# A change to a kernel

A Trainium2 kernel in Tile for eight cores. Each change is traced through the code before it is run; then its result is given, and at the end why.

## The inputs

From the reference program:

~~~python
kernel_name = 'mk_vit_tower_d1_tok_img1024_r4_202159'
~~~

The reference program's inputs, by name, type and shape, before any split over the cores:

~~~text
x: bfloat16 [64, 3, 96, 96]
L0_tok_ln1_g: bfloat16 [768]
L0_tok_ln1_b: bfloat16 [768]
L0_tok_W_proj: bfloat16 [768, 256]
L0_tok_b_proj: bfloat16 [256]
L0_tok_ln2_g: bfloat16 [256]
L0_tok_ln2_b: bfloat16 [256]
L0_tok_cls_token: bfloat16 [1, 1, 256]
L0_tok_pos_emb: bfloat16 [1, 37, 256]
L0_attn_Wq: bfloat16 [256, 256]
L0_attn_bq: bfloat16 [256]
L0_attn_Wk: bfloat16 [256, 256]
L0_attn_bk: bfloat16 [256]
L0_attn_Wv: bfloat16 [256, 256]
L0_attn_bv: bfloat16 [256]
L0_ffn_router_w: bfloat16 [256, 8]
L0_ffn_router_b: bfloat16 [8]
L0_ffn_w1: bfloat16 [8, 256, 1024]
L0_ffn_b1: bfloat16 [8, 1024]
L0_ffn_w2: bfloat16 [8, 1024, 256]
L0_ffn_b2: bfloat16 [8, 256]
L0_ffn_ln_g: bfloat16 [256]
L0_ffn_ln_b: bfloat16 [256]
~~~

## The kernel

This version passes the check below. Parts that the changes do not touch are left out, as marked.

~~~python
from concourse import mybir
import concourse.bass as bass
BF = mybir.dt.bfloat16
F16 = mybir.dt.float16
F32 = mybir.dt.float32
U32 = mybir.dt.uint32
AF = mybir.ActivationFunctionType
ALU = mybir.AluOpType
AX = mybir.AxisListType
ALLC = ("core_a", "core_b", "hbm")
G = [list(range(8))]
NT = 296
TW = [111, 111, 74]
TO = [0, 111, 222]
CAP = 444
EPS = 1e-5
def input_shard_spec():
    return {
        "x": (ALLC, None, None, None),
        "L0_ffn_w1": (ALLC, None, None),
        "L0_ffn_b1": (ALLC, None),
        "L0_ffn_w2": (ALLC, None, None),
        "L0_ffn_b2": (ALLC, None),
    }
def kernel(tc, ins, outs):
    nc = tc.nc
    V, S, P, T = nc.vector, nc.scalar, nc.gpsimd, nc.tensor
    out = outs[0]
    ins = {k: v[(slice(None),) * len(v.shape)] for k, v in ins.items()}
    ydr = nc.dram_tensor("ydr", [8 * NT, 256], BF)
    osrc = nc.dram_tensor("osrc", [8 * NT, 256], BF)
    with tc.sbuf_pool(name="cst", bufs=1) as cp, tc.sbuf_pool(name="wk", bufs=1) as wk, \
            tc.sbuf_pool(name="sm", bufs=1) as sm:
        xs = [cp.tile([96, 768], BF, name=f"xs{c}") for c in range(3)]
        W = cp.tile([128, 2, 3, 256], BF, name="W")
        gb = cp.tile([128, 2, 2, 3], BF, name="gb")
        rows = cp.tile([1, 4, 256], BF, name="rows")
        Wq = cp.tile([128, 2, 256], BF, name="Wq")
        Wk = cp.tile([128, 2, 256], BF, name="Wk")
        Wv = cp.tile([128, 2, 256], BF, name="Wv")
        bq = cp.tile([128, 2], BF, name="bq")
        bc = cp.tile([128, 6, 256], BF, name="bc")
        pos = cp.tile([111, 256], BF, name="pos")
        rw = cp.tile([128, 2, 8], BF, name="rw")
        rbb = cp.tile([128, 8], BF, name="rbb")
        w1 = cp.tile([128, 2, 1024], BF, name="w1")
        w2 = cp.tile([128, 8, 256], BF, name="w2")
        b1n = cp.tile([8, 128], BF, name="b1n")
        onesb = cp.tile([128, 512], BF, name="onesb")
        idb = cp.tile([128, 128], BF, name="idb")
        idh = cp.tile([128, 128], F16, name="idh")
        idf = cp.tile([128, 128], F32, name="idf")
        zc = cp.tile([128, 1], F32, name="zc")
        PT = wk.tile([128, 6, NT], BF, name="PT")
        SQ = wk.tile([128, 6, NT], BF, name="SQ")
        xw = [wk.tile([96, 6, 128], BF, name=f"xw{c}") for c in range(3)]
        epst = cp.tile([128, 1], F32, name="epst")
        mb = cp.tile([128, 1], F32, name="mb")
        mnc = cp.tile([128, 1], F32, name="mnc")
        mcl = cp.tile([128, 1], F32, name="mcl")
        zm = cp.tile([111, 111], BF, name="zm")
        amask = cp.tile([111, 111], BF, name="amask")
        g6 = cp.tile([128, 6], F32, name="g6")
        whi = [wk.tile([128, 257], BF, name=f"whi{c}") for c in range(6)]
        wlo = [wk.tile([128, 256], BF, name=f"wlo{c}") for c in range(6)]
        csB = cp.tile([128, 256], F32, name="csB")
        cc = cp.tile([128, 256], F32, name="cc")
        pb = cp.tile([111, 256], F32, name="pb")
        M = cp.tile([128, 2, 256], F16, name="M")
        ucol = cp.tile([128, 2], F32, name="ucol")
        WvT = cp.tile([128, 2, 256], BF, name="WvT")
        rws = cp.tile([128, 8], F32, name="rws")
        rwc = cp.tile([128, 2, 8], F32, name="rwc")
        b1T = cp.tile([128, 8], F32, name="b1T")
        psA = tc.psum_pool(name="psA", bufs=2)
        pa = psA.__enter__()
        def bank(shape, dt=F32, tag="b"):
            return pa.tile(shape, dt, tag=tag, name="bk")
        def warm(pool_tile, n):
            for _ in range(n):
                T.matmul(pool_tile, onesb[:, 0:128], onesb[:], start=True, stop=True)
        xin = ins["x"]
        sy = nc.sync
        KO = (0, 3, 1, 4, 2, 5)
        Wf = W[:].rearrange("p h c e -> p (h c) e")
        gcol = gb[:].rearrange("p a h c -> p a (h c)")
        def xload(eng, c):
            eng.dma_start(out=xs[c][:], in_=xin[:, c, :, :].rearrange("b (q i) w -> b q (i w)", i=8))
        def col(name, j):
            return ins[name].rearrange("(h p c) -> p h c", h=2, c=3)
        with tc.manual_schedule(engines={mybir.EngineType.PE, mybir.EngineType.Activation, mybir.EngineType.DVE,
# ... lines 92 to 127 left out
            pps = []
            def reorder(c):
                V.tensor_copy(xw[c][:].rearrange("p w (i j) -> p w i j", i=8),
                              xs[c][:].rearrange("p (i w j) -> p w i j", i=8, w=6))
            def transp(c):
                pp = bank([128, 6, 96], BF, tag=("c0", "c1", "c0")[c])
                for w in range(6):
                    T.transpose(pp[:, w, :], xw[c][:, w, :], idb[0:96, 0:96])
                pps.append(pp)
            def patch(c, s):
                src = pps[c][:].rearrange("p w (b h s) -> p s b h w", b=8, s=2)[:, s]
                dst = PT[:, s * 3 + c, :].rearrange("p (b n) -> p b n", b=8)[:, :, 1:37].rearrange("p b (h w) -> p b h w", h=6)
                if s == 0:
                    V.tensor_copy(dst, src)
                else:
                    S.copy(dst, src)
            def mkhi(q):
                V.tensor_scalar(whi[q][:, 0:256], Wf[:, q, :], g6[:, q:q + 1], None, ALU.mult)
            def mklo(q):
                V.scalar_tensor_tensor(wlo[q][:], Wf[:, q, :], g6[:, q:q + 1], whi[q][:, 0:256], ALU.mult, ALU.subtract)
            reorder(0)
            transp(0)
            warm(wb[:], 2)
            V.tensor_copy(idh[:], idb[:])
            patch(0, 0)
            patch(0, 1)
# ... lines 154 to 170 left out
            for q in (2, 5):
                wc = wk.tile([128, 256], F32, name=f"wc{q}")
                S.mul(wc[:], Wf[:, q, :], g6[:, q:q + 1])
                P.tensor_tensor(wlo[q][:], wc[:], whi[q][:, 0:256], ALU.subtract)
            for q in (0, 3, 1, 4):
                S.activation(SQ[:, q, :], PT[:, q, :], AF.Square)
            for q in (2, 5):
                P.tensor_tensor(SQ[:, q, :], PT[:, q, :], PT[:, q, :], ALU.mult)
            aps = []
            def proj(t):
                n, o = TW[t], TO[t]
                ap_ = bank([111, 260], tag=f"c{t}")
                for i, q in enumerate(KO):
                    T.matmul(ap_[0:n, 0:257], PT[:, q, o:o + n], whi[q][:], start=(i == 0), stop=False)
                for i, q in enumerate(KO):
                    T.matmul(ap_[0:n, 0:256], PT[:, q, o:o + n], wlo[q][:], start=False, stop=(i == 5))
                for i, q in enumerate(KO):
                    T.matmul(ap_[0:n, 258:259], SQ[:, q, o:o + n], onesb[:, 0:1], start=(i == 0), stop=(i == 5))
                aps.append(ap_)
            csp = bank([128, 2, 256])
            for k in range(6):
                T.matmul(csp[:, 0, :], gcol[:, 0, k:k + 1].to_broadcast([128, 128]), Wf[:, k, :], start=(k == 0), stop=(k == 5))
            S.mul(csB[:], csp[:, 0, :], -1.0 / 768.0)
            proj(0)
            ccp = bank([128, 256])
            for k in range(6):
                T.matmul(ccp[:], gcol[:, 1, k:k + 1].to_broadcast([128, 128]), Wf[:, k, :], start=(k == 0), stop=False)
            T.matmul(ccp[:], onesb[0:1, 0:128], rows[:, 0, :], start=False, stop=True)
            S.copy(cc[:], ccp[:])
            proj(1)
            proj(2)
            mp = bank([128, 2, 256])
            for i in range(2):
                for q in range(2):
                    T.matmul(mp[:, i, :], Wq[:, q, i * 128:(i + 1) * 128], Wk[:, q, :], start=(q == 0), stop=(q == 1))
            up = bank([128, 2])
            for j in range(2):
                for q in range(2):
                    T.matmul(up[:, j:j + 1], Wk[:, q, j * 128:(j + 1) * 128], bq[:, q:q + 1], start=(q == 0), stop=(q == 1))
            P.dma_start(out=rbb[:], in_=ins["L0_ffn_router_b"].partition_broadcast(128))
            P.dma_start(out=bc[:, 5, :], in_=ins["L0_attn_bv"].partition_broadcast(128))
            V.tensor_scalar(mnc[:], mb[:], -1.0, None, ALU.is_gt)
            V.tensor_scalar(mcl[:], mb[:], -1.0, None, ALU.is_lt)
            pb1 = cp.tile([111, 256], F32, name="pb1")
            pb2 = cp.tile([111, 256], F32, name="pb2")
            P.tensor_scalar(pb1[:], bc[0:111, 1, :], mnc[0:111, :], None, ALU.mult)
            P.tensor_scalar(pb2[:], bc[0:111, 4, :], mcl[0:111, :], None, ALU.mult)
            P.tensor_tensor(pb1[:], pb1[:], pos[:], ALU.add)
            P.tensor_tensor(pb[:], pb1[:], pb2[:], ALU.add)
            P.memset(zm[:], 0.0)
            P.affine_select(amask[:], zm[:], [[-37, 3], [0, 37]], ALU.is_ge, -1e30, base=0, channel_multiplier=1)
            P.affine_select(amask[:], amask[:], [[37, 3], [0, 37]], ALU.is_ge, -1e30, base=36, channel_multiplier=-1)
            P.affine_select(amask[:], amask[:], [[-1, 111]], ALU.not_equal, -1e30, base=0, channel_multiplier=1)
        V.tensor_copy(idf[:], idb[:])
        def attn_prep():
            S.copy(M[:], mp[:])
            S.mul(ucol[:], up[:], 1.0 / 256.0)
            vp = bank([128, 2, 256], BF)
            for j in range(2):
                for q in range(2):
                    T.transpose(vp[:, j, q * 128:(q + 1) * 128], Wv[:, q, j * 128:(j + 1) * 128], idb[:])
            S.copy(WvT[:], vp[:])
        def router_prep():
            rwp = bank([128, 8])
            for j in range(2):
                T.matmul(rwp[:], onesb[:, 0:128], rw[:, j, :], start=(j == 0), stop=(j == 1))
            V.tensor_scalar(rws[:], rwp[:], 1.0 / 256.0, None, ALU.mult)
            for j in range(2):
                V.tensor_tensor(rwc[:, j, :], rw[:, j, :], rws[:], ALU.subtract)
            b1p = bank([128, 8], BF)
            T.transpose(b1p[:], b1n[:], idb[0:8, 0:8])
            V.tensor_copy(b1T[:], b1p[:])
        h2 = [wk.tile([111, 256], F32, name=f"h2{t}") for t in range(3)]
        hb = [wk.tile([111, 256], F32, name=f"hb{t}") for t in range(3)]
        y = [wk.tile([111, 256], BF, name=f"y{t}") for t in range(3)]
        lg = sm.tile([111, 3, 8], F32, name="lg")
        V.memset(lg[:], 0.0)
        m8 = sm.tile([111, 3, 8], F32, name="m8")
        V.memset(m8[:], 0.0)
        xnT = [wk.tile([128, 2, 111], F16, name=f"xnT{t}") for t in range(3)]
        tT = [wk.tile([128, 2, 111], F16, name=f"tT{t}") for t in range(3)]
        def rstd(dst, var, n, mbias=None):
            l = sm.tile([111, 1], F32, tag="lnv", bufs=8, name="lnv")
            S.activation(l[0:n, :], var, AF.Ln, bias=epst[0:n, :])
            S.activation(dst, l[0:n, :], AF.Exp, scale=-0.5, bias=(mbias if mbias is not None else 0.0))
        def chain(t):
            n, o = TW[t], TO[t]
            ap_ = aps[t]
            ms = sm.tile([111, 4], F32, tag="ms", bufs=3, name="ms")
            V.tensor_scalar(ms[0:n, 0:1], ap_[0:n, 256:257], ap_[0:n, 256:257], 1.0 / 768.0 / 768.0, ALU.mult, ALU.mult)
            V.scalar_tensor_tensor(ms[0:n, 1:2], ap_[0:n, 258:259], 1.0 / 768.0, ms[0:n, 0:1], ALU.mult, ALU.subtract)
            rstd(ms[0:n, 2:3], ms[0:n, 1:2], n)
            t1 = wk.tile([111, 256], F32, tag="t1", bufs=3, name="t1")
            V.scalar_tensor_tensor(t1[0:n, :], csB[0:n, :], ap_[0:n, 256:257], ap_[0:n, 0:256], ALU.mult, ALU.add)
            yield
            z = wk.tile([111, 256], F32, tag="z", bufs=3, name="z")
            V.scalar_tensor_tensor(z[0:n, :], t1[0:n, :], ms[0:n, 2:3], cc[0:n, :], ALU.mult, ALU.add)
            st = sm.tile([111, 6], F32, tag="st", bufs=6, name="st")
            mv = sm.tile([111, 3], F32, tag="mv", bufs=9, name="mv")
            V.bn_stats(st[0:n, :], z[0:n, :])
            V.bn_aggr(mv[0:n, 0:2], st[0:n, :])
            rstd(mv[0:n, 2:3], mv[0:n, 1:2], n, mb[0:n, :])
            u = wk.tile([111, 256], F32, tag="u", bufs=3, name="u")
            V.scalar_tensor_tensor(u[0:n, :], z[0:n, :], mv[0:n, 0:1], bc[0:n, 0, :], ALU.subtract, ALU.mult)
            yield
            h = wk.tile([111, 256], F32, tag="h", bufs=3, name="h")
            V.scalar_tensor_tensor(h[0:n, :], u[0:n, :], mv[0:n, 2:3], pb[0:n, :], ALU.mult, ALU.add)
            st2 = sm.tile([111, 6], F32, tag="st", bufs=6, name="st2")
            mv2 = sm.tile([111, 3], F32, tag="mv", bufs=9, name="mv2")
            V.bn_stats(st2[0:n, :], h[0:n, :])
            V.bn_aggr(mv2[0:n, 0:2], st2[0:n, :])
            rstd(mv2[0:n, 2:3], mv2[0:n, 1:2], n)
            hv = wk.tile([111, 256], F32, tag="hv", bufs=3, name="hv")
            P.tensor_tensor(hv[0:n, :], h[0:n, :], bc[0:n, 5, :], ALU.add)
            yield
            xn = wk.tile([111, 256], F16, tag="xn", bufs=3, name="xn")
            V.tensor_scalar(xn[0:n, :], h[0:n, :], mv2[0:n, 0:1], mv2[0:n, 2:3], ALU.subtract, ALU.mult)
            xp = bank([128, 2, 112], F16, tag=f'c{t}')
            for j in range(2):
                T.transpose(xp[:, j, 0:n], xn[0:n, j * 128:(j + 1) * 128], idh[0:n, 0:n])
            S.copy(xnT[t][:, :, 0:n], xp[:, :, 0:n])
            yield
            tp = bank([128, 2, 111], tag=f'c{t}')
            for j in range(2):
                for i in range(2):
                    T.matmul(tp[:, j, 0:n], M[:, i, j * 128:(j + 1) * 128], xnT[t][:, i, 0:n], start=(i == 0), stop=(i == 1))
                S.activation(tT[t][:, j, 0:n], tp[:, j, 0:n], AF.Identity, scale=1.0 / 256.0, bias=ucol[:, j:j + 1])
            yield
            scp = bank([111, 111], tag=f'c{t}')
            for i in range(2):
                T.matmul(scp[0:n, 0:n], tT[t][:, i, 0:n], xnT[t][:, i, 0:n], start=(i == 0), stop=False)
            T.matmul(scp[0:n, 0:n], idb[0:n, 0:n], amask[0:n, 0:n], start=False, stop=True)
            vps = bank([111, 256], tag=f'c{t}')
            for i in range(2):
                T.matmul(vps[0:n, :], xnT[t][:, i, 0:n], WvT[:, i, :], start=(i == 0), stop=(i == 1))
            ex = sm.tile([111, 3], F32, tag="ex", bufs=3, name="ex")
            V.tensor_reduce(ex[0:n, 0:1], scp[0:n, 0:n], AX.X, ALU.max, negate=True)
            p = wk.tile([111, 111], F16, tag="p", bufs=3, name="p")
            S.activation(p[0:n, 0:n], scp[0:n, 0:n], AF.Exp, bias=ex[0:n, 0:1], accum_out=ex[0:n, 1:2])
            v = wk.tile([111, 256], F16, tag="v", bufs=3, name="v")
            S.copy(v[0:n, :], vps[0:n, :])
            V.reciprocal(ex[0:n, 2:3], ex[0:n, 1:2])
            yield
            ptp = bank([111, 111], F16, tag=f'c{t}')
            T.transpose(ptp[0:n, 0:n], p[0:n, 0:n], idh[0:n, 0:n])
            pT = wk.tile([111, 111], F16, tag="pT", bufs=3, name="pT")
            V.tensor_copy(pT[0:n, 0:n], ptp[0:n, 0:n])
            ops = bank([111, 256], tag=f'c{t}')
            T.matmul(ops[0:n, :], pT[0:n, 0:n], v[0:n, :], start=True, stop=True)
            V.scalar_tensor_tensor(h2[t][0:n, :], ops[0:n, :], ex[0:n, 2:3], hv[0:n, :], ALU.mult, ALU.add)
            yield
            hp = bank([128, 256], tag=f'c{t}')
            hpv = hp[:, 0:222].rearrange("p (j n) -> p j n", j=2)
            for j in range(2):
                T.transpose(hpv[:, j, 0:n], h2[t][0:n, j * 128:(j + 1) * 128], idf[0:n, 0:n])
            st3 = sm.tile([111, 6], F32, tag="st", bufs=6, name="st3")
            mv3 = sm.tile([111, 3], F32, tag="mv", bufs=9, name="mv3")
            V.bn_stats(st3[0:n, :], h2[t][0:n, :])
            V.bn_aggr(mv3[0:n, 0:2], st3[0:n, :])
            h2T = wk.tile([128, 2, 111], F32, tag="h2T", bufs=3, name="h2T")
            S.copy(h2T[:, :, 0:n], hpv[:, :, 0:n])
            rstd(mv3[0:n, 2:3], mv3[0:n, 1:2], n)
            yield
            lp = bank([111, 8], tag=f'c{t}')
            for j in range(2):
                T.matmul(lp[0:n, :], h2T[:, j, 0:n], rwc[:, j, :], start=(j == 0), stop=(j == 1))
            V.scalar_tensor_tensor(lg[0:n, t, :], lp[0:n, :], mv3[0:n, 2:3], rbb[0:n, :], ALU.mult, ALU.add)
            V.max(m8[0:n, t, :], lg[0:n, t, :])
            yield
            nm = sm.tile([111, 1], F32, tag="nm", bufs=3, name="nm")
            V.scalar_tensor_tensor(nm[0:n, :], mv3[0:n, 0:1], -1.0, mv3[0:n, 2:3], ALU.mult, ALU.mult)
            S.activation(y[t][0:n, :], h2[t][0:n, :], AF.Identity, bias=nm[0:n, :], scale=mv3[0:n, 2:3])
        for t in range(3):
            for step, _ in enumerate(chain(t)):
                if t == 0 and step == 2:
                    attn_prep()
                if t == 0 and step == 5:
                    router_prep()
        s12 = sm.tile([111, 3, 1], F32, name="s12")
        V.tensor_tensor(s12[:], m8[:, :, 0:1], m8[:, :, 1:2], ALU.add)
        d = sm.tile([111, 3, 8], F32, name="d")
        V.scalar_tensor_tensor(d[:], lg[:], 2.0, s12[:].to_broadcast([111, 3, 8]), ALU.mult, ALU.subtract)
        e1 = sm.tile([111, 3, 8], F32, name="e1")
        S.activation(e1[:], d[:], AF.Exp, scale=-1.0)
        mk = sm.tile([111, 3, 8], F32, name="mk")
        V.tensor_tensor(mk[:], lg[:], m8[:, :, 1:2].to_broadcast([111, 3, 8]), ALU.is_ge)
        V.tensor_scalar(e1[:], e1[:], 1.0, None, ALU.add)
        V.reciprocal(e1[:], e1[:])
        gt = sm.tile([111, 3, 8], F32, name="gt")
        V.tensor_tensor(gt[:], e1[:], mk[:], ALU.mult)
        GH = sm.tile([111, 3, 8, 2], F16, name="GH")
        V.tensor_copy(GH[:, :, :, 0:1], gt[:].unsqueeze(3))
        V.tensor_tensor(GH[:, :, :, 1:2], gt[:].unsqueeze(3), GH[:, :, :, 0:1], ALU.subtract)
        gp = bank([16, 3, 112], F16)
        for t in range(3):
            n, o = TW[t], TO[t]
            T.transpose(gp[:, t, 0:n], GH[0:n, t, :, :].rearrange("p e h -> p (e h)"), idh[0:n, 0:n])
        XS = sm.tile([16, NT], F16, name="XS")
        V.tensor_copy(XS[:, 0:222].rearrange("p (t n) -> p t n", t=2), gp[:, 0:2, 0:111])
        V.tensor_copy(XS[:, 222:296], gp[:, 2, 0:74])
        X = sm.tile([16, NT], F16, name="X")
        with tc.collective(replica_groups=G, shared_outs=[ydr[:, :], X[:]], sems=4) as cc1:
            yv = ydr[:, :].rearrange("(R n) f -> R n f", R=8)
            ii = []
            i1 = cc1.remote_dma_broadcast_einops(X[:], XS[:], remote_sem=cc1.sems[0], rearrange="R (S a) f -> S (R a) f")
            for t in range(3):
                n, o = TW[t], TO[t]
                ii.append(cc1.remote_dma_broadcast_einops(yv[:, o:o + n, :], y[t][0:n, :], remote_sem=cc1.sems[1 + t], repeat="R p f -> S R p f"))
            cc1.wait_inc(cc1.sems[0], i1, acquire=[X[:]])
            for t in range(3):
                cc1.wait_inc(cc1.sems[1 + t], ii[t], acquire=[ydr[:, :]])
        psA.__exit__(None, None, None)
        on16 = cp.tile([16, 2, 4, 32], F16, name="on16")
        P.memset(on16[:], 1.0)
        sel = cp.tile([16, 2, 128], F16, name="sel")
# ... lines 386 to 388 left out
        SS = [2.0 ** -5, 2.0 ** -10, 2.0 ** -15, 2.0 ** -20]
        DL = 2.0 ** -24
        selF = cp.tile([128, 32], F32, name="selF")
        selJ = cp.tile([128, 2, 32], F16, name="selJ")
        V.tensor_reduce(selF[:], idf[:].rearrange("p (q j) -> p j q", q=4), AX.X, ALU.add)
        V.tensor_copy(selJ[:, 0, :], selF[:])
        V.tensor_scalar(selJ[:, 1, :], selF[:], 0.5, None, ALU.mult)
        jrow = cp.tile([128, 32], F32, name="jrow")
        P.iota(jrow[:], [[1, 32]], base=0, channel_multiplier=0, allow_small_or_imprecise_dtypes=True)
        jj = cp.tile([128, 32], F32, name="jj")
        V.tensor_tensor(jj[:], selF[:], jrow[:], ALU.mult)
        pidx = cp.tile([128, 1], F32, name="pidx")
        V.tensor_reduce(pidx[:], jj[:], AX.X, ALU.add)
        TC = cp.tile([128, 5], F32, name="TC")
        V.tensor_scalar(TC[:, 0:1], pidx[:], SS[0], DL, ALU.mult, ALU.add)
        for r in range(1, 4):
            V.tensor_scalar(TC[:, r:r + 1], pidx[:], SS[r], DL + SS[r] - SS[0], ALU.mult, ALU.add)
        V.memset(TC[:, 4:5], DL + SS[3] - SS[0])
        U = cp.tile([111, 111], BF, name="U")
        P.affine_select(U[:], onesb[0:111, 0:111], [[1, 111]], ALU.is_gt, 0.0, base=0, channel_multiplier=-1)
        io = cp.tile([111, 111, 12], F16, name="io")
        P.iota(io[:], [[1, 111], [0, 12]], base=0, channel_multiplier=0, allow_small_or_imprecise_dtypes=True)
        thr3 = cp.tile([111, 3], F32, name="thr3")
        P.iota(thr3[:], [[111, 3]], base=111, channel_multiplier=0, allow_small_or_imprecise_dtypes=True)
        val = cp.tile([111, 24, 3], F32, name="val")
        P.iota(val[:, :, 0:1].rearrange("p (t r) o -> p t r o", t=3), [[3, 3], [8, 8], [0, 1]], base=0, channel_multiplier=0, allow_small_or_imprecise_dtypes=True)
        P.iota(val[:, :, 1:2], [[0, 24], [0, 1]], base=0, channel_multiplier=1, allow_small_or_imprecise_dtypes=True)
        zt = cp.tile([128, 592], BF, name="zt")
# ... lines 417 to 420 left out
        xt = sm.tile([111, 3, 8, 2], F16, name="xt")
        P.memset(xt[:], 0.0)
        V2 = sm.tile([111, 24], F32, name="V2")
        offs = sm.tile([111, 25], F32, name="offs")
        V.memset(offs[:], 0.0)
        z24 = cp.tile([111, 24], F32, name="z24")
        V.memset(z24[:], 0.0)
        ge = sm.tile([111, 24, 5], F32, name="ge")
# ... lines 429 to 433 left out
        with tc.psum_pool(name="psV", bufs=1) as pv, tc.psum_pool(name="psW", bufs=3) as pw:
            VA = pv.tile([128, 512], F32, name="VA")
            VB = pv.tile([128, 512], F32, name="VB")
            for i in range(2):
                T.matmul((VA, VB)[i][:, 0:NT], sel[:, i, :], X[:], start=True, stop=True)
            xtp = pw.tile([111, 3, 16], F16, tag="w", name="xtp")
# ... lines 440 to 442 left out
            jA = wk.tile([128, NT], BF, name="jA")
            jB = wk.tile([128, NT], BF, name="jB")
            jC = wk.tile([128, 32], BF, name="jC")
            thr = TC[:, 0:1]
            bs = TC
            for r in range(4):
                cnt = sm.tile([128, 2], F16, tag="cnt", bufs=2, name="cnt")
# ... lines 450 to 452 left out
                cps = pw.tile([128, 32], F32, tag="w", name="cps")
                for i in range(2):
                    T.matmul(cps[:], cnt[:, i:i + 1].to_broadcast([128, 128]), selJ[:, i, :], start=(i == 0), stop=(i == 1))
                nf = sm.tile([128, 1], F32, tag="nf", bufs=2, name="nf")
                V.tensor_scalar(jC[:], cps[:], 8 * NT - 4 * NT / 2 - CAP - 0.6, 0.0, ALU.is_lt, ALU.add, accum_out=nf[:])
                nb = sm.tile([128, 5], F32, tag="nb", bufs=2, name="nb")
# ... lines 459 to 466 left out
            mm = sm.tile([111, 24], BF, name="mm")
            V.tensor_scalar(mm[:], V2[:], thr[0:111, :], None, ALU.is_gt)
            ep = pw.tile([111, 2, 24], F32, tag="w", name="ep")
            T.matmul(ep[:, 0, :], onesb[0:111, 0:111], mm[:], start=True, stop=True)
            T.matmul(ep[:, 1, :], U[:], mm[:], start=True, stop=True)
            vm = sm.tile([111, 24, 3], F32, name="vm")
            P.tensor_tensor(vm[:], val[:], mm[:].unsqueeze(2).to_broadcast([111, 24, 3]), ALU.mult)
            V.tensor_tensor_scan(offs[:, 1:25], ep[:, 0, :], z24[:], 0.0, ALU.add, ALU.add)
            slot = sm.tile([111, 24], F32, name="slot")
            V.tensor_tensor(slot[:], offs[:, 0:24], ep[:, 1, :], ALU.add)
            V.tensor_tensor(ge[:, :, 1:4], slot[:].unsqueeze(2).to_broadcast([111, 24, 3]), thr3[:].unsqueeze(1).to_broadcast([111, 24, 3]), ALU.is_ge)
            his = sm.tile([111, 24], F32, name="his")
            V.tensor_reduce(his[:], ge[:, :, 1:4], AX.X, ALU.add)
            lo = sm.tile([111, 24], F16, name="lo")
            V.scalar_tensor_tensor(lo[:], his[:], -111.0, slot[:], ALU.mult, ALU.add)
            B = sm.tile([111, 24, 4], F32, name="B")
            P.tensor_tensor(B[:], ge[:, :, 0:4], ge[:, :, 1:5], ALU.subtract)
            D = sm.tile([111, 24, 4, 3], F16, name="D")
            P.tensor_tensor(D[:], B[:].unsqueeze(3).to_broadcast([111, 24, 4, 3]), vm[:].unsqueeze(2).to_broadcast([111, 24, 4, 3]), ALU.mult)
            A = [wk.tile([111, 111, 12], F16, name=f"A{i}") for i in range(2)]
            for i in range(2):
                V.tensor_tensor(A[i][:], io[:], lo[:, i * 12:(i + 1) * 12].unsqueeze(1).to_broadcast([111, 111, 12]), ALU.is_equal)
            rp = pw.tile([12, 111], F32, tag="w", name="rp")
            for c in range(24):
                T.matmul(rp[:], D[:, c, :, :].rearrange("p k v -> p (k v)"), A[c // 12][:, :, c % 12], start=(c == 0), stop=(c == 23))
            Rt = sm.tile([12, 111], F16, name="Rt")
            V.tensor_copy(Rt[:], rp[:])
            rq = pw.tile([111, 12], F16, tag="w", name="rq")
            T.transpose(rq[:], Rt[:], idh[0:12, 0:12])
            R = sm.tile([111, 4, 3], F32, name="R")
            V.tensor_copy(R[:].rearrange("p k v -> p (k v)"), rq[:])
            gidx = sm.tile([111, 4], U32, name="gidx")
            V.scalar_tensor_tensor(gidx[:].unsqueeze(2), R[:, :, 0:1], 37.0, R[:, :, 1:2], ALU.mult, ALU.add)
            emp = sm.tile([111, 4], F32, name="emp")
            V.tensor_scalar(emp[:].unsqueeze(2), R[:, :, 2:3], 0.0, 100000.0, ALU.is_le, ALU.mult)
            sidx = sm.tile([111, 4], U32, name="sidx")
            V.tensor_tensor(sidx[:], gidx[:], emp[:], ALU.add)
        recv = [wk.tile([111, 8, 256], BF, name=f"recv{t}") for t in range(3)]
        with tc.psum_pool(name="psE", bufs=2) as pe, tc.psum_pool(name="psO", bufs=1) as po, tc.psum_pool(name="psH", bufs=4) as ph:
            oo2 = [po.tile([111, 2, 256], F32, name=f"oo{k}") for k in range(2)]
            oo = [oo2[k // 2][:, k % 2, :] for k in range(4)]
            xg = []
            for k in range(4):
                g = wk.tile([111, 256], BF, name=f"xg{k}")
# ... lines 511 to 514 left out
            hTs = [wk.tile([128, 8, 222], BF, name=f"hT{hf}") for hf in range(2)]
            with tc.manual_schedule(engines={mybir.EngineType.PE}):
                for k in range(2):
                    T.matmul(oo2[k][:], onesb[0:1, 0:111], rows[:, 2, :].unsqueeze(1).to_broadcast([1, 2, 256]), start=True, stop=False)
                wb2 = ph.tile([128, 512], F32, tag="h", name="wb2")
                warm(wb2[:], 8)
                def ffn2(g):
                    hf, jh = g // 8, g % 8
                    for kk in range(2):
                        T.matmul(oo[hf * 2 + kk], hTs[hf][:, jh, kk * 111:(kk + 1) * 111], w2[:, jh, :], start=False, stop=(jh == 7 and kk == 1))
                xinTs = []
                def xpose(hf):
                    xinT = wk.tile([128, 2, 222], BF, tag="xinT", bufs=2, name="xinT")
                    for kk in range(2):
                        k = hf * 2 + kk
                        tp = pe.tile([128, 2, 112], BF, tag="tp", name="tp")
                        for j in range(2):
                            T.transpose(tp[:, j, 0:111], xg[k][:, j * 128:(j + 1) * 128], idb[0:111, 0:111])
                        V.tensor_copy(xinT[:, :, kk * 111:(kk + 1) * 111], tp[:, :, 0:111])
                    xinTs.append(xinT)
                xpose(0)
                for g in range(16):
# ... lines 537 to 539 left out
                    hps = ph.tile([128, 512], F32, tag="h", name="hps")
# ... lines 541 to 547 left out
            for hf in range(2):
                for kk in range(2):
                    k = hf * 2 + kk
                    oe = wk.tile([111, 256], BF, tag="oe", bufs=4, name="oe")
# ... lines 552 to 566 left out
        tc.add_manual_dep(pre.ins, gelu.ins.name, mybir.DependencyInfo(mybir.DependencyClass.NoSync, mybir.DependencyReason.DATA), reason="table after the last gelu")
        res = [wk.tile([111, 256], BF, name=f"res{t}") for t in range(3)]
        fin = [wk.tile([111, 8, 256], BF, name=f"fin{t}") for t in range(3)]
        with tc.psum_pool(name="psF", bufs=1) as pf:
            wb3 = pf.tile([128, 512], F32, name="wb3")
            warm(wb3[:], 10)
            for t in range(3):
                n = TW[t]
                fp = pf.tile([111, 256], F32, name=f"fp{t}")
                for r in range(8):
                    T.matmul(fp[0:n, :], idb[0:n, 0:n], recv[t][0:n, r, :], start=(r == 0), stop=(r == 7))
                st4 = sm.tile([111, 6], F32, tag="st", bufs=6, name="st4")
                mv4 = sm.tile([111, 3], F32, tag="mv", bufs=9, name="mv4")
# ... lines 580 to 582 left out
                u4 = wk.tile([111, 256], F32, tag="u", bufs=3, name="u4")
# ... lines 584 to 597 left out
~~~

## The check

Each version is built for the chip and then run in the instruction-level simulator with its race detector on. The run must end, and the outputs must be finite and agree with the reference within bounds. A version can fail by a data race, a semaphore race, a deadlock, NaN or inf, wrong values, a read of memory that it has not written, or a refusal by the build. The simulator fills memory that was never written with NaN and refuses most reads of bytes that still belong to an earlier tile. Tile gives a tile its slot at its first write; tiles of one tag take their slots in the order in which the code first writes them, while other ready work may be reordered; a deadlock over slots is found when the kernel is built. The race detector takes semaphore waits and drains, with what follows from them, as order. Queue order serves between TensorE's matmuls and transposes, except in the row-tile case below; on another engine it does not order a compute instruction's write after an earlier compute instruction's read, whatever the distance. It also counts as data races, when nothing orders them, two engines on one PSUM bank and 32-partition quadrant, reads included; two matmuls from different row tiles of one tiling mode into one bank and quadrant; and two Pool instructions in which different Q7 cores both read or both write the same 16 partitions, the cores being counted from each operand's start partition. A wait on an engine's compute instruction covers its earlier compute instructions. Most reads of SBUF or PSUM bytes last written under another tensor's name are refused, padding included.

## Change 1, to the kernel above

~~~diff
--- before.py
+++ after.py
@@ -192,21 +192,6 @@
                 T.matmul(csp[:, 0, :], gcol[:, 0, k:k + 1].to_broadcast([128, 128]), Wf[:, k, :], start=(k == 0), stop=(k == 5))
             S.mul(csB[:], csp[:, 0, :], -1.0 / 768.0)
             proj(0)
-            ccp = bank([128, 256])
-            for k in range(6):
-                T.matmul(ccp[:], gcol[:, 1, k:k + 1].to_broadcast([128, 128]), Wf[:, k, :], start=(k == 0), stop=False)
-            T.matmul(ccp[:], onesb[0:1, 0:128], rows[:, 0, :], start=False, stop=True)
-            S.copy(cc[:], ccp[:])
-            proj(1)
-            proj(2)
-            mp = bank([128, 2, 256])
-            for i in range(2):
-                for q in range(2):
-                    T.matmul(mp[:, i, :], Wq[:, q, i * 128:(i + 1) * 128], Wk[:, q, :], start=(q == 0), stop=(q == 1))
-            up = bank([128, 2])
-            for j in range(2):
-                for q in range(2):
-                    T.matmul(up[:, j:j + 1], Wk[:, q, j * 128:(j + 1) * 128], bq[:, q:q + 1], start=(q == 0), stop=(q == 1))
             P.dma_start(out=rbb[:], in_=ins["L0_ffn_router_b"].partition_broadcast(128))
             P.dma_start(out=bc[:, 5, :], in_=ins["L0_attn_bv"].partition_broadcast(128))
             V.tensor_scalar(mnc[:], mb[:], -1.0, None, ALU.is_gt)
@@ -222,24 +207,6 @@
             P.affine_select(amask[:], amask[:], [[37, 3], [0, 37]], ALU.is_ge, -1e30, base=36, channel_multiplier=-1)
             P.affine_select(amask[:], amask[:], [[-1, 111]], ALU.not_equal, -1e30, base=0, channel_multiplier=1)
         V.tensor_copy(idf[:], idb[:])
-        def attn_prep():
-            S.copy(M[:], mp[:])
-            S.mul(ucol[:], up[:], 1.0 / 256.0)
-            vp = bank([128, 2, 256], BF)
-            for j in range(2):
-                for q in range(2):
-                    T.transpose(vp[:, j, q * 128:(q + 1) * 128], Wv[:, q, j * 128:(j + 1) * 128], idb[:])
-            S.copy(WvT[:], vp[:])
-        def router_prep():
-            rwp = bank([128, 8])
-            for j in range(2):
-                T.matmul(rwp[:], onesb[:, 0:128], rw[:, j, :], start=(j == 0), stop=(j == 1))
-            V.tensor_scalar(rws[:], rwp[:], 1.0 / 256.0, None, ALU.mult)
-            for j in range(2):
-                V.tensor_tensor(rwc[:, j, :], rw[:, j, :], rws[:], ALU.subtract)
-            b1p = bank([128, 8], BF)
-            T.transpose(b1p[:], b1n[:], idb[0:8, 0:8])
-            V.tensor_copy(b1T[:], b1p[:])
         h2 = [wk.tile([111, 256], F32, name=f"h2{t}") for t in range(3)]
         hb = [wk.tile([111, 256], F32, name=f"hb{t}") for t in range(3)]
         y = [wk.tile([111, 256], BF, name=f"y{t}") for t in range(3)]
@@ -253,99 +220,190 @@
             l = sm.tile([111, 1], F32, tag="lnv", bufs=8, name="lnv")
             S.activation(l[0:n, :], var, AF.Ln, bias=epst[0:n, :])
             S.activation(dst, l[0:n, :], AF.Exp, scale=-0.5, bias=(mbias if mbias is not None else 0.0))
+        ops, order = {}, []
+        def add(name, eng, dur, deps, fn):
+            ops[name] = (eng, dur, deps, fn)
+            order.append(name)
         def chain(t):
             n, o = TW[t], TO[t]
-            ap_ = aps[t]
-            ms = sm.tile([111, 4], F32, tag="ms", bufs=3, name="ms")
-            V.tensor_scalar(ms[0:n, 0:1], ap_[0:n, 256:257], ap_[0:n, 256:257], 1.0 / 768.0 / 768.0, ALU.mult, ALU.mult)
-            V.scalar_tensor_tensor(ms[0:n, 1:2], ap_[0:n, 258:259], 1.0 / 768.0, ms[0:n, 0:1], ALU.mult, ALU.subtract)
-            rstd(ms[0:n, 2:3], ms[0:n, 1:2], n)
-            t1 = wk.tile([111, 256], F32, tag="t1", bufs=3, name="t1")
-            V.scalar_tensor_tensor(t1[0:n, :], csB[0:n, :], ap_[0:n, 256:257], ap_[0:n, 0:256], ALU.mult, ALU.add)
-            yield
-            z = wk.tile([111, 256], F32, tag="z", bufs=3, name="z")
-            V.scalar_tensor_tensor(z[0:n, :], t1[0:n, :], ms[0:n, 2:3], cc[0:n, :], ALU.mult, ALU.add)
-            st = sm.tile([111, 6], F32, tag="st", bufs=6, name="st")
-            mv = sm.tile([111, 3], F32, tag="mv", bufs=9, name="mv")
-            V.bn_stats(st[0:n, :], z[0:n, :])
-            V.bn_aggr(mv[0:n, 0:2], st[0:n, :])
-            rstd(mv[0:n, 2:3], mv[0:n, 1:2], n, mb[0:n, :])
-            u = wk.tile([111, 256], F32, tag="u", bufs=3, name="u")
-            V.scalar_tensor_tensor(u[0:n, :], z[0:n, :], mv[0:n, 0:1], bc[0:n, 0, :], ALU.subtract, ALU.mult)
-            yield
-            h = wk.tile([111, 256], F32, tag="h", bufs=3, name="h")
-            V.scalar_tensor_tensor(h[0:n, :], u[0:n, :], mv[0:n, 2:3], pb[0:n, :], ALU.mult, ALU.add)
-            st2 = sm.tile([111, 6], F32, tag="st", bufs=6, name="st2")
-            mv2 = sm.tile([111, 3], F32, tag="mv", bufs=9, name="mv2")
-            V.bn_stats(st2[0:n, :], h[0:n, :])
-            V.bn_aggr(mv2[0:n, 0:2], st2[0:n, :])
-            rstd(mv2[0:n, 2:3], mv2[0:n, 1:2], n)
-            hv = wk.tile([111, 256], F32, tag="hv", bufs=3, name="hv")
-            P.tensor_tensor(hv[0:n, :], h[0:n, :], bc[0:n, 5, :], ALU.add)
-            yield
-            xn = wk.tile([111, 256], F16, tag="xn", bufs=3, name="xn")
-            V.tensor_scalar(xn[0:n, :], h[0:n, :], mv2[0:n, 0:1], mv2[0:n, 2:3], ALU.subtract, ALU.mult)
-            xp = bank([128, 2, 112], F16, tag=f'c{t}')
+            tag = f"c{t}"
+            x = {}
+            def A(name, eng, dur, deps, fn):
+                add(f"{name}{t}", eng, dur, [q if q in ops else f"{q}{t}" for q in deps], fn)
+            def small(nm, w):
+                x[nm] = sm.tile([111, w], F32, name=f"{nm}_{t}")
+                return x[nm][0:n, :]
+            def big(nm, dt=F32, w=256):
+                x[nm] = wk.tile([111, w], dt, name=f"{nm}_{t}")
+                return x[nm][0:n, :]
+            ms, mv, mv2, mv3 = small("ms", 3), small("mv", 3), small("mv2", 3), small("mv3", 3)
+            st, st2, st3, ex = small("st", 6), small("st2", 6), small("st3", 6), small("ex", 3)
+            l1, l2, l3, l4, nm = (small(f"l{i}", 1) for i in range(5))
+            t1, z, u, h, hv = (big(f"{q}") for q in ("t1", "z", "u", "h", "hv"))
+            xn, p, pT, v = big("xn", F16), big("p", F16, 111), big("pT", F16, 111), big("v", F16)
+            h2T = wk.tile([128, 2, 111], F32, name=f"h2T_{t}")
+            H2, Y = h2[t][0:n, :], y[t][0:n, :]
+            ps = {}
+            def ln(dst, var):
+                return lambda: S.activation(dst, var, AF.Ln, bias=epst[0:n, :])
+            def rs(dst, l, mbias=0.0):
+                return lambda: S.activation(dst, l, AF.Exp, scale=-0.5, bias=mbias)
+            if t:
+                A("proj", "PE", 1.7, ["proj" + str(t - 1)], lambda: proj(t))
+            A("ms0", "DVE", .13, ["proj"], lambda: V.tensor_scalar(ms[:, 0:1], aps[t][0:n, 256:257], aps[t][0:n, 256:257], 1.0 / 768.0 / 768.0, ALU.mult, ALU.mult))
+            A("ms1", "DVE", .07, ["ms0"], lambda: V.scalar_tensor_tensor(ms[:, 1:2], aps[t][0:n, 258:259], 1.0 / 768.0, ms[:, 0:1], ALU.mult, ALU.subtract))
+            A("t1", "DVE", .4, ["proj", "csB"], lambda: V.scalar_tensor_tensor(t1, csB[0:n, :], aps[t][0:n, 256:257], aps[t][0:n, 0:256], ALU.mult, ALU.add))
+            A("ln1", "ACT", .19, ["ms1"], ln(l1, ms[:, 1:2]))
+            A("rs1", "ACT", .12, ["ln1"], rs(ms[:, 2:3], l1))
+            A("z", "DVE", .4, ["t1", "rs1", "cc"], lambda: V.scalar_tensor_tensor(z, t1, ms[:, 2:3], cc[0:n, :], ALU.mult, ALU.add))
+            A("bn1", "DVE", .335, ["z"], lambda: V.bn_stats(st, z))
+            A("ag1", "DVE", .075, ["bn1"], lambda: V.bn_aggr(mv[:, 0:2], st))
+            A("ln2", "ACT", .19, ["ag1"], ln(l2, mv[:, 1:2]))
+            A("rs2", "ACT", .19, ["ln2"], rs(mv[:, 2:3], l2, mb[0:n, :]))
+            A("u", "DVE", .4, ["ag1"], lambda: V.scalar_tensor_tensor(u, z, mv[:, 0:1], bc[0:n, 0, :], ALU.subtract, ALU.mult))
+            A("h", "DVE", .4, ["u", "rs2"], lambda: V.scalar_tensor_tensor(h, u, mv[:, 2:3], pb[0:n, :], ALU.mult, ALU.add))
+            A("hv", "POOL", .65, ["h"], lambda: P.tensor_tensor(hv, h, bc[0:n, 5, :], ALU.add))
+            A("bn2", "DVE", .335, ["h"], lambda: V.bn_stats(st2, h))
+            A("ag2", "DVE", .075, ["bn2"], lambda: V.bn_aggr(mv2[:, 0:2], st2))
+            A("ln3", "ACT", .19, ["ag2"], ln(l3, mv2[:, 1:2]))
+            A("rs3", "ACT", .12, ["ln3"], rs(mv2[:, 2:3], l3))
+            A("xn", "DVE", .33, ["h", "rs3"], lambda: V.tensor_scalar(xn, h, mv2[:, 0:1], mv2[:, 2:3], ALU.subtract, ALU.mult))
+            def f():
+                ps["xp"] = bank([128, 2, 112], F16, tag=tag)
+                for j in range(2):
+                    T.transpose(ps["xp"][:, j, 0:n], xn[:, j * 128:(j + 1) * 128], idh[0:n, 0:n])
+            A("xp", "PE", .2, ["xn"], f)
+            A("xnT", "ACT", .24, ["xp"], lambda: S.copy(xnT[t][:, :, 0:n], ps["xp"][:, :, 0:n]))
+            def f():
+                ps["tp"] = bank([128, 2, 111], tag=tag)
+                for j in range(2):
+                    for i in range(2):
+                        T.matmul(ps["tp"][:, j, 0:n], M[:, i, j * 128:(j + 1) * 128], xnT[t][:, i, 0:n], start=(i == 0), stop=(i == 1))
+            A("tp", "PE", .4, ["xnT", "M"], f)
+            A("tT0", "ACT", .24, ["tp", "ucol"], lambda: S.activation(tT[t][:, 0, 0:n], ps["tp"][:, 0, 0:n], AF.Identity, scale=1.0 / 256.0, bias=ucol[:, 0:1]))
+            A("tT1", "DVE", .25, ["tp", "ucol"], lambda: V.tensor_scalar(tT[t][:, 1, 0:n], ps["tp"][:, 1, 0:n], 1.0 / 256.0, ucol[:, 1:2], ALU.mult, ALU.add))
+            def f():
+                ps["sc"] = bank([111, 111], tag=tag)
+                sc = ps["sc"][0:n, 0:n]
+                T.matmul(sc, idb[0:n, 0:n], amask[0:n, 0:n], start=True, stop=False)
+                for i in range(2):
+                    T.matmul(sc, tT[t][:, i, 0:n], xnT[t][:, i, 0:n], start=False, stop=(i == 1))
+            A("sc", "PE", .3, ["tT0", "tT1"], f)
+            A("mx", "DVE", .18, ["sc"], lambda: V.tensor_reduce(ex[:, 0:1], ps["sc"][0:n, 0:n], AX.X, ALU.max, negate=True))
+            A("p", "ACT", .33, ["mx"], lambda: S.activation(p[:, 0:n], ps["sc"][0:n, 0:n], AF.Exp, bias=ex[:, 0:1], accum_out=ex[:, 1:2]))
+            def f():
+                ps["v"] = bank([111, 256], tag=tag)
+                for i in range(2):
+                    T.matmul(ps["v"][0:n, :], xnT[t][:, i, 0:n], WvT[:, i, :], start=(i == 0), stop=(i == 1))
+            A("vp", "PE", .43, ["sc", "WvT"], f)
+            A("v", "ACT", .264, ["vp"], lambda: S.copy(v, ps["v"][0:n, :]))
+            A("rc", "DVE", .075, ["p"], lambda: V.reciprocal(ex[:, 2:3], ex[:, 1:2]))
+            def f():
+                ps["pt"] = bank([111, 111], F16, tag=tag)
+                T.transpose(ps["pt"][0:n, 0:n], p[:, 0:n], idh[0:n, 0:n])
+            A("pt", "PE", .1, ["p"], f)
+            A("pT", "DVE", .122, ["pt"], lambda: V.tensor_copy(pT[:, 0:n], ps["pt"][0:n, 0:n]))
+            def f():
+                ps["o"] = bank([111, 256], tag=tag)
+                T.matmul(ps["o"][0:n, :], pT[:, 0:n], v, start=True, stop=True)
+            A("o", "PE", .22, ["pT", "v"], f)
+            A("h2", "DVE", .4, ["o", "rc", "hv"], lambda: V.scalar_tensor_tensor(H2, ps["o"][0:n, :], ex[:, 2:3], hv, ALU.mult, ALU.add))
+            def f():
+                ps["hp"] = bank([128, 2, 111], tag=tag)
+                for j in range(2):
+                    T.transpose(ps["hp"][:, j, 0:n], H2[:, j * 128:(j + 1) * 128], idf[0:n, 0:n])
+            A("hp", "PE", .4, ["h2"], f)
+            A("h2T", "ACT", .24, ["hp"], lambda: S.copy(h2T[:, :, 0:n], ps["hp"][:, :, 0:n]))
+            A("bn3", "DVE", .335, ["h2"], lambda: V.bn_stats(st3, H2))
+            A("ag3", "DVE", .075, ["bn3"], lambda: V.bn_aggr(mv3[:, 0:2], st3))
+            A("ln4", "ACT", .19, ["ag3"], ln(l4, mv3[:, 1:2]))
+            A("rs4", "ACT", .12, ["ln4"], rs(mv3[:, 2:3], l4))
+            def f():
+                ps["lp"] = bank([111, 8], tag=tag)
+                for j in range(2):
+                    T.matmul(ps["lp"][0:n, :], h2T[:, j, 0:n], rwc[:, j, :], start=(j == 0), stop=(j == 1))
+            A("lp", "PE", .75, ["h2T", "rwc"], f)
+            A("lg", "DVE", .14, ["lp", "rs4"], lambda: V.scalar_tensor_tensor(lg[0:n, t, :], ps["lp"][0:n, :], mv3[:, 2:3], rbb[0:n, :], ALU.mult, ALU.add))
+            A("m8", "DVE", .08, ["lg"], lambda: V.max(m8[0:n, t, :], lg[0:n, t, :]))
+            A("nm", "DVE", .07, ["rs4"], lambda: V.scalar_tensor_tensor(nm, mv3[:, 0:1], -1.0, mv3[:, 2:3], ALU.mult, ALU.mult))
+            A("y", "ACT", .5, ["nm"], lambda: S.activation(Y, H2, AF.Identity, bias=nm, scale=mv3[:, 2:3]))
+        add("proj0", "PE", 0.0, [], lambda: None)
+        add("csB", "ACT", 0.0, [], lambda: None)
+        pp_ = {}
+        def f():
+            pp_["cc"] = bank([128, 256])
+            for k in range(6):
+                T.matmul(pp_["cc"][:], gcol[:, 1, k:k + 1].to_broadcast([128, 128]), Wf[:, k, :], start=(k == 0), stop=False)
+            T.matmul(pp_["cc"][:], onesb[0:1, 0:128], rows[:, 0, :], start=False, stop=True)
+        add("ccm", "PE", .9, [], f)
+        add("cc", "ACT", .26, ["ccm"], lambda: S.copy(cc[:], pp_["cc"][:]))
+        def f():
+            pp_["M"] = bank([128, 2, 256])
+            for i in range(2):
+                for q in range(2):
+                    T.matmul(pp_["M"][:, i, :], Wq[:, q, i * 128:(i + 1) * 128], Wk[:, q, :], start=(q == 0), stop=(q == 1))
+        add("Mm", "PE", .5, ["ccm"], f)
+        add("M", "ACT", .48, ["Mm"], lambda: S.copy(M[:], pp_["M"][:]))
+        def f():
+            pp_["u"] = bank([128, 2])
             for j in range(2):
-                T.transpose(xp[:, j, 0:n], xn[0:n, j * 128:(j + 1) * 128], idh[0:n, 0:n])
-            S.copy(xnT[t][:, :, 0:n], xp[:, :, 0:n])
-            yield
-            tp = bank([128, 2, 111], tag=f'c{t}')
+                for q in range(2):
+                    T.matmul(pp_["u"][:, j:j + 1], Wk[:, q, j * 128:(j + 1) * 128], bq[:, q:q + 1], start=(q == 0), stop=(q == 1))
+        add("um", "PE", .15, ["Mm"], f)
+        add("ucol", "ACT", .06, ["um"], lambda: S.mul(ucol[:], pp_["u"][:], 1.0 / 256.0))
+        def f():
+            pp_["v"] = bank([128, 2, 256], BF)
             for j in range(2):
-                for i in range(2):
-                    T.matmul(tp[:, j, 0:n], M[:, i, j * 128:(j + 1) * 128], xnT[t][:, i, 0:n], start=(i == 0), stop=(i == 1))
-                S.activation(tT[t][:, j, 0:n], tp[:, j, 0:n], AF.Identity, scale=1.0 / 256.0, bias=ucol[:, j:j + 1])
-            yield
-            scp = bank([111, 111], tag=f'c{t}')
-            for i in range(2):
-                T.matmul(scp[0:n, 0:n], tT[t][:, i, 0:n], xnT[t][:, i, 0:n], start=(i == 0), stop=False)
-            T.matmul(scp[0:n, 0:n], idb[0:n, 0:n], amask[0:n, 0:n], start=False, stop=True)
-            vps = bank([111, 256], tag=f'c{t}')
-            for i in range(2):
-                T.matmul(vps[0:n, :], xnT[t][:, i, 0:n], WvT[:, i, :], start=(i == 0), stop=(i == 1))
-            ex = sm.tile([111, 3], F32, tag="ex", bufs=3, name="ex")
-            V.tensor_reduce(ex[0:n, 0:1], scp[0:n, 0:n], AX.X, ALU.max, negate=True)
-            p = wk.tile([111, 111], F16, tag="p", bufs=3, name="p")
-            S.activation(p[0:n, 0:n], scp[0:n, 0:n], AF.Exp, bias=ex[0:n, 0:1], accum_out=ex[0:n, 1:2])
-            v = wk.tile([111, 256], F16, tag="v", bufs=3, name="v")
-            S.copy(v[0:n, :], vps[0:n, :])
-            V.reciprocal(ex[0:n, 2:3], ex[0:n, 1:2])
-            yield
-            ptp = bank([111, 111], F16, tag=f'c{t}')
-            T.transpose(ptp[0:n, 0:n], p[0:n, 0:n], idh[0:n, 0:n])
-            pT = wk.tile([111, 111], F16, tag="pT", bufs=3, name="pT")
-            V.tensor_copy(pT[0:n, 0:n], ptp[0:n, 0:n])
-            ops = bank([111, 256], tag=f'c{t}')
-            T.matmul(ops[0:n, :], pT[0:n, 0:n], v[0:n, :], start=True, stop=True)
-            V.scalar_tensor_tensor(h2[t][0:n, :], ops[0:n, :], ex[0:n, 2:3], hv[0:n, :], ALU.mult, ALU.add)
-            yield
-            hp = bank([128, 256], tag=f'c{t}')
-            hpv = hp[:, 0:222].rearrange("p (j n) -> p j n", j=2)
+                for q in range(2):
+                    T.transpose(pp_["v"][:, j, q * 128:(q + 1) * 128], Wv[:, q, j * 128:(j + 1) * 128], idb[:])
+        add("vm", "PE", .3, ["um"], f)
+        add("WvT", "ACT", .48, ["vm"], lambda: S.copy(WvT[:], pp_["v"][:]))
+        def f():
+            pp_["rw"] = bank([128, 8])
             for j in range(2):
-                T.transpose(hpv[:, j, 0:n], h2[t][0:n, j * 128:(j + 1) * 128], idf[0:n, 0:n])
-            st3 = sm.tile([111, 6], F32, tag="st", bufs=6, name="st3")
-            mv3 = sm.tile([111, 3], F32, tag="mv", bufs=9, name="mv3")
-            V.bn_stats(st3[0:n, :], h2[t][0:n, :])
-            V.bn_aggr(mv3[0:n, 0:2], st3[0:n, :])
-            h2T = wk.tile([128, 2, 111], F32, tag="h2T", bufs=3, name="h2T")
-            S.copy(h2T[:, :, 0:n], hpv[:, :, 0:n])
-            rstd(mv3[0:n, 2:3], mv3[0:n, 1:2], n)
-            yield
-            lp = bank([111, 8], tag=f'c{t}')
+                T.matmul(pp_["rw"][:], onesb[:, 0:128], rw[:, j, :], start=(j == 0), stop=(j == 1))
+        add("rwm", "PE", .1, ["vm"], f)
+        add("rws", "DVE", .07, ["rwm"], lambda: V.tensor_scalar(rws[:], pp_["rw"][:], 1.0 / 256.0, None, ALU.mult))
+        def f():
             for j in range(2):
-                T.matmul(lp[0:n, :], h2T[:, j, 0:n], rwc[:, j, :], start=(j == 0), stop=(j == 1))
-            V.scalar_tensor_tensor(lg[0:n, t, :], lp[0:n, :], mv3[0:n, 2:3], rbb[0:n, :], ALU.mult, ALU.add)
-            V.max(m8[0:n, t, :], lg[0:n, t, :])
-            yield
-            nm = sm.tile([111, 1], F32, tag="nm", bufs=3, name="nm")
-            V.scalar_tensor_tensor(nm[0:n, :], mv3[0:n, 0:1], -1.0, mv3[0:n, 2:3], ALU.mult, ALU.mult)
-            S.activation(y[t][0:n, :], h2[t][0:n, :], AF.Identity, bias=nm[0:n, :], scale=mv3[0:n, 2:3])
+                V.tensor_tensor(rwc[:, j, :], rw[:, j, :], rws[:], ALU.subtract)
+        add("rwc", "DVE", .16, ["rws"], f)
+        def f():
+            pp_["b1"] = bank([128, 8], BF)
+            T.transpose(pp_["b1"][:], b1n[:], idb[0:8, 0:8])
+        add("b1m", "PE", .1, ["rwm"], f)
+        add("b1T", "DVE", .07, ["b1m"], lambda: V.tensor_copy(b1T[:], pp_["b1"][:]))
         for t in range(3):
-            for step, _ in enumerate(chain(t)):
-                if t == 0 and step == 2:
-                    attn_prep()
-                if t == 0 and step == 5:
-                    router_prep()
+            chain(t)
+        LAT = {"PE": .26, "ACT": .23, "DVE": .2, "POOL": .2}
+        rank = {}
+        def rk(name):
+            if name not in rank:
+                eng, dur, _, _ = ops[name]
+                rank[name] = dur + max([LAT[eng] + rk(s) for s in order if name in ops[s][2]], default=0.0)
+            return rank[name]
+        for q in order:
+            rk(q)
+        done, free, todo, seq = {}, dict.fromkeys(LAT, 0.0), list(order), []
+        while todo:
+            best = None
+            for q in todo:
+                eng, dur, deps, fn = ops[q]
+                if any(d not in done for d in deps):
+                    continue
+                ready = max([done[d] + LAT[ops[d][0]] - (.08 if ops[d][0] == eng else 0.0) for d in deps], default=0.0)
+                start = max(ready, free[eng])
+                key = (start, -rank[q])
+                if best is None or key < best[0]:
+                    best = (key, q, start)
+            _, q, start = best
+            eng, dur, _, _ = ops[q]
+            done[q] = free[eng] = start + dur
+            todo.remove(q)
+            seq.append(q)
+        with tc.manual_schedule(engines={mybir.EngineType.PE, mybir.EngineType.Activation, mybir.EngineType.DVE, mybir.EngineType.Pool}):
+            for q in seq:
+                ops[q][3]()
         s12 = sm.tile([111, 3, 1], F32, name="s12")
         V.tensor_tensor(s12[:], m8[:, :, 0:1], m8[:, :, 1:2], ALU.add)
         d = sm.tile([111, 3, 8], F32, name="d")
~~~

### Trace

1. The diff, hunk by hunk.
 - Hunk 1 removes from the first manual block the `ccp` matmuls and their copy to `cc`, `proj(1)`, `proj(2)`, and the `mp` and `up` matmuls. These use PSUM tags `b`, `c1` and `c2`.
 - Hunk 2 removes `attn_prep` and `router_prep` (writers of `M`, `ucol`, `WvT`, `rws`, `rwc`, `b1T`).
 - Hunk 3 adds an op table, `ops` and `order`, with `add`. `chain(t)` is rewritten to register closures under string names with dependency names. Per-chain tiles get their own names in place of rotating tags. The preparation work comes back as named ops.
 - Hunk 3 also adds a list scheduler that produces `seq`. A second `tc.manual_schedule` over PE, Activation, DVE and Pool then emits the closures in that order.

2. Producers of the moved work. `cc` is written by op `cc` and read by `z`, whose list holds `"cc"`. `M` and `ucol` are listed by `tp`, `tT0` and `tT1`. `WvT` is listed by `vp`, and `rwc` by `lp`. `b1T` has no reader in the table, and its op is emitted before the later code. All five former products still have a writer ahead of their readers.

3. Late binding. `def f()` is redefined many times, but each `A(...)` or `add(...)` stores the function object of that moment. `t`, `n`, `ps` and `tag` are locals of one `chain` call. `aps[t]` is looked up when the closure runs, and `proj1` depends on `proj0`, `proj2` on `proj1`, so `aps` is appended in index order. This closes.

4. PSUM tag `b`, two slots. The order is `csp`, `cc`, `M`, `u`, `v`, `rw`, `b1`, then `gp`, with any earlier `b` tiles in lines left out. `um` needs the slot of `cc`'s bank, and its list is only `["Mm"]`. Could PE wait for ACT while ACT waits for PE? The copy `cc` waits for `ccm`, which precedes `um` on PE. `vm` likewise needs the copy `M`, fed by `Mm`, and `rwm` needs `ucol`, fed by `um`. Each release needs only earlier PE work, unless the ACT queue holds something blocked in front of it. The scheduler emits ops in order of modelled start, so such a blocker is not evident.

5. Operands. `tT1` moves half of the evacuation to DVE: one PSUM input, an immediate and the fp32 pointer scalar `ucol[:, 1:2]`, with fp16 output in SBUF. `ms0` takes PSUM column 256 as tensor and as pointer scalar; the Trainium skill limits a VectorE instruction to one PSUM tensor input and says pointer scalars do not count. `hp` as `[128, 2, 111]` F32 is 888 bytes, under one 2 KiB bank. `sc` now starts with the mask matmul under `start=True`, and the two others accumulate, so the sum is the same. These are legal.

6. Dependency names. The resolver is `[q if q in ops else f"{q}{t}" for q in deps]`, and ops are stored as `f"{name}{t}"`. Can a stored name equal a bare dependency name?
 - For t = 0, op `h` is stored as `h0` and op `h2` as `h20`. A dependency `"h2"` is not in `ops`, so it becomes `h20`. Correct.
 - For t = 1 the names are `h1` and `h21`; `"h2"` is still absent, so it becomes `h21`. Correct.
 - For t = 2, `A("h", ...)` stores the key `h2`. Op `A("h2", ...)` is stored as `h22`. Then `A("hp", "PE", .4, ["h2"], f)` finds `"h2" in ops` true, and the dependency stays `h2`, which is the op that writes `h`, not the one that writes `H2`. The same happens to `A("bn3", "DVE", .335, ["h2"], ...)`.

7. Other collisions of the same kind. `"t1"` would need an op `t`; `"ms0"`, `"bn1"`, `"ln1"`, `"rs1"` and `"ag1"` would need ops `ms`, `bn`, `ln`, `rs`, `ag`; `"tT0"` and `"tT1"` would need `tT`. None of these is registered. `"M"`, `"cc"`, `"csB"` and `"proj0"` are meant as globals. Only `h2` collides.

8. What chain 2 loses. `hp2` transposes `H2`, that is `h2[2][0:74, :]`, and `bn32` runs `V.bn_stats(st3, H2)`. Their only listed predecessor is now the write of `h_2`. The writer of `H2` is `h22`, with list `["o", "rc", "hv"]`. Does the scheduler nevertheless happen to put `h22` first?

9. Timing by hand, with τ = `done["h2"]`. `bn32` is ready at τ + .20 − .08 = τ + .12; `hp2` at τ + .20. The path to `h22` passes through:
 - `bn2` end τ + .455, `ag2` τ + .65, `ln3` τ + 1.04, `rs3` τ + 1.31, `xn` τ + 1.87;
 - `xp` τ + 2.27, `xnT` τ + 2.77, `tp` τ + 3.40, `tT1` τ + 3.91, `sc` about τ + 4.44;
 - `mx` τ + 4.88, `p` τ + 5.41, `pt` τ + 5.74, `pT` τ + 6.12, `o` τ + 6.54.
 So `h22` starts no earlier than about τ + 6.8.

10. Could PE be kept full for those 6.6 units, so that `hp2` loses every tie? The key is `(start, -rank[q])`, so a ready op wins as soon as PE has a gap. One chain's PE work after projection is .2 + .4 + .3 + .43 + .1 + .22 + .4 + .75 = 2.8. With nothing of chains 0 and 1 done by τ, 5.6 plus chain 2's own 1.65 would remain. But τ follows `proj2`, and hence two projections of 1.7 and then chain 2's normalisation, during which chains 0 and 1 advance. Those chains also wait on ACT and DVE between their PE ops, so PE gaps occur. `hp2` fills one, ahead of `h22`. `bn32` similarly takes DVE time during the ACT and PE waits of the path in step 9.

11. Effect of the emission order. `for q in seq: ops[q][3]()` emits the read of `h2[2]` before the instruction that writes it. Tile derives dependencies from the accesses in the order traced, so the early read gets no read-after-write edge; at most the later `h22` is held behind the read. Does anything else write `h2[2]` earlier? The tile is created by `h2 = [wk.tile([111, 256], F32, name=f"h2{t}") for t in range(3)]` with no memset, and `h22` is its sole printed writer. The read therefore reaches a tile that has never been written.

12. Downstream of it, `h2T2`, `lp2`, `ag32`, `ln42` and `rs42` take the early values, so the logits `lg[:, 2, :]` and `y[2]` would carry NaN even if the read itself were let through. Chains 0 and 1 stay correct.

13. Weighing. The name collision `h2` follows from the strings alone, and the modelled times put the reader first by several units. The first event is the read of `h2[2]` before any write. The unwritten read comes before a NaN in an output; a build-time stop, because the tile has no slot at that read, is a lesser possibility. The forecast is a failure by a read of memory that was never written.

Verdict before the run: it reads memory that it has not written, or goes out of bounds (chance of passing: 3 in 100).

### Result

The version produced NaN or inf.

~~~text
concourse.bass_interp.WorkerFailure: Worker process crashed during simulation: 1 (exit code 1), 2 (exit code 1), 3 (exit code 1), 4 (exit code 1), 5 (exit code 1), 6 (exit code 1), 7 (exit code 1), 8 (exit code 1)
Worker 1 raised bass_rust.NonfiniteError: bk_541 has 18944 nan elements, 100%
(The other workers' errors are in this exception's `raised`, and on stderr.)
~~~

## Trying a fix

Step 6 found it: chain 2 resolves "h2" to the writer of `h`. The 18944 NaN elements of bk_541 fit 128 × 2 × 74, the `hp` view that `h2T` reads. The resolver must prefer the chain's own name; renaming one op would leave the ambiguity.

~~~diff
--- before.py
+++ after.py
@@ -230,5 +230,5 @@
             x = {}
             def A(name, eng, dur, deps, fn):
-                add(f"{name}{t}", eng, dur, [q if q in ops else f"{q}{t}" for q in deps], fn)
+                add(f"{name}{t}", eng, dur, [f"{q}{t}" if f"{q}{t}" in ops else q for q in deps], fn)
             def small(nm, w):
                 x[nm] = sm.tile([111, w], F32, name=f"{nm}_{t}")
~~~

Every local dependency is registered before its user, so "h2" in chain 2 becomes `h22`, and `hp2` and `bn32` follow the write of `H2`. Globals such as "cc", "M" and "proj0" have no suffixed twin and stay as they are. The emission order and ranks change, which could expose a deadlock over the two slots of a PSUM tag; the slot releases still appear to precede their reuse, so a pass is likely. Chance of passing: 90 in 100.

The patched version passed the check.

The pass confirms that the one-line resolver change cures the fault: chain 2's readers now follow the write of `H2`. It gives up nothing of the change and adds no needless order; it was not run on a chip. That the resolver "must prefer" the chain's own name is too strong: step 7 finds that "Only `h2` collides", so renaming that op would also remove the present collision. No other printed place needs mending.

## Why change 1 failed

The deciding rule comes from the code: the emission loop follows `seq`, and Tile takes dependencies from the accesses in the order traced, so a dependency lost from the table can put a read ahead of its write. Before the change, the generator wrote `h2[t]` above its transposes and statistics, so no name lookup was involved.

On a chip (not run) the failing version's program would still read `h2[2]` before its write, so stale bytes would give wrong logits and `y[2]`: harm.

The trace in hindsight. The cause was right, found in step 6 and carried through steps 8 to 12, but the reported form was not.

Step 13 is false in "a failure by a read of memory that was never written": the simulator raised `NonfiniteError`, so the unwritten read surfaced as NaN, the value that step 12 foresaw.

Step 2 is false in "All five former products": it names six, `cc`, `M`, `ucol`, `WvT`, `rwc` and `b1T`.

The sums of step 9 recount within about .02, and the 2.8, 5.6 and 1.65 of step 10 exactly. Step 10's claim of gaps on PE is an estimate, which the result supports. Step 2's remark on `b1T` and step 4's earlier `b` tiles rest on left-out lines. No build-time stop over the slot occurred, and the patched version, with its changed emission order, met no deadlock either.

To carry over. When a change builds a dependency table from concatenated names and indices, list every generated key and check that each dependency name resolves to the op that is meant. Here the first resolver took `h` + `2` for `h2`; the patched one looks up the chain's own key first, so the equal strings do no harm.
